# A change to a kernel

A Trainium2 kernel in Tile for eight cores. Each change is traced through the code before it is run; then its result is given, and at the end why.

## The inputs

From the reference program:

~~~python
kernel_name = 'mk_flamingo_gated_d1_seqx_r4_5b9086'
~~~

The reference program's inputs, by name, type and shape, before any split over the cores:

~~~text
x: bfloat16 [4, 512, 256]
ctx_1024: bfloat16 [4, 512, 256]
g_xattn: bfloat16 [1]
g_ffn: bfloat16 [1]
L0_xattn_Wq: bfloat16 [256, 256]
L0_xattn_bq: bfloat16 [256]
L0_xattn_Wk: bfloat16 [256, 256]
L0_xattn_bk: bfloat16 [256]
L0_xattn_Wv: bfloat16 [256, 256]
L0_xattn_bv: bfloat16 [256]
L0_xattn_Wo: bfloat16 [256, 256]
L0_xattn_bo: bfloat16 [256]
L0_ffn_q_node_w: bfloat16 [15, 256]
L0_ffn_q_node_b: bfloat16 [15]
L0_ffn_q_w1: bfloat16 [16, 256, 64]
L0_ffn_q_b1: bfloat16 [16, 64]
L0_ffn_q_w2: bfloat16 [16, 64, 256]
L0_ffn_q_b2: bfloat16 [16, 256]
L0_ffn_k_node_w: bfloat16 [15, 256]
L0_ffn_k_node_b: bfloat16 [15]
L0_ffn_k_w1: bfloat16 [16, 256, 64]
L0_ffn_k_b1: bfloat16 [16, 64]
L0_ffn_k_w2: bfloat16 [16, 64, 256]
L0_ffn_k_b2: bfloat16 [16, 256]
L0_ffn_v_node_w: bfloat16 [15, 256]
L0_ffn_v_node_b: bfloat16 [15]
L0_ffn_v_w1: bfloat16 [16, 256, 64]
L0_ffn_v_b1: bfloat16 [16, 64]
L0_ffn_v_w2: bfloat16 [16, 64, 256]
L0_ffn_v_b2: bfloat16 [16, 256]
~~~

## The kernel

This version passes the check below.

~~~python
from contextlib import ExitStack
import ml_dtypes
import numpy as np
import concourse.bass as bass
from concourse import mybir
from concourse.kernels.custom_comms.operand import DstId, get_peer_info, remote_transfer
from concourse.libnrt import PhysicalAddress, logical_to_physical_core_id
F32 = mybir.dt.float32
F16 = mybir.dt.float16
BF = mybir.dt.bfloat16
ACT = mybir.ActivationFunctionType
ALU = mybir.AluOpType
AX = mybir.AxisListType
BIG = 2.0**100
SHIFT = -16 * float(np.log(2.0))
NODE_POS = {"k": 0, "v": 32, "q": 64}
def input_shard_spec():
    b = ("core_a", "core_b")
    return {"x": (b, None, None), "ctx_1024": (b, None, None)}
def _tree_matrix():
    rows = np.zeros((16, 16), np.float32)
    for leaf in range(16):
        node = leaf + 15
        rights = 0
        while node > 0:
            parent = (node - 1) // 2
            right = node == 2 * parent + 2
            rows[parent, leaf] = 1.0 if right else -1.0
            rights += int(right)
            node = parent
        rows[15, leaf] = -rights
    return rows
def kernel(tc, ins, outs):
    nc = tc.nc
    out = outs[0]
    PE, V, S, G, SP = nc.tensor, nc.vector, nc.scalar, nc.gpsimd, nc.sync
    tree = _tree_matrix()
    bf = ml_dtypes.bfloat16
    def u16(m):
        return np.ascontiguousarray(m).view(np.uint16).reshape(128, -1)
    rm = np.zeros((128, 2), np.float32)
    for h in range(8):
        rm[16 * h : 16 * h + 16, h % 2] = 1.0
    c1 = np.concatenate([u16(np.eye(128).astype(bf)), u16(np.eye(128, dtype=np.float16)), u16(rm)], axis=1)
    c_1 = nc.inline_tensor(c1.view(bf), name="c_1")
    pl = np.zeros((128, 96), np.float16)
    nb = np.zeros((128, 2), bf)
    pm = np.zeros((96, 1024), bf)
    for n in NODE_POS.values():
        pl[n : n + 16, n : n + 16] = tree
        pl[n + 15, n + 16] = 1.0
        nb[n + 15] = 1.0
        pm[n : n + 16] = np.repeat(np.eye(16), 64, axis=1) * -BIG
    future = [np.arange(128)[:, None] > 2 * np.arange(64)[None, :] + p for p in range(2)]
    fm = (np.concatenate(future, axis=1) * -BIG).astype(bf)
    c2 = np.concatenate([u16(fm), u16(pl), u16(nb), u16(np.eye(128, dtype=np.float32))], axis=1)
    c_2 = nc.inline_tensor(c2.view(bf), name="c_2")
    c_pm = nc.inline_tensor(pm, name="c_pm")
    mk = np.zeros((2, 128, 256), np.float32)
    for p in range(2):
        mk[p] = np.where(np.arange(256)[None, :] <= 2 * np.arange(128)[:, None] + p, 0.0, -1e30)
    c_mask = nc.inline_tensor(mk, name="c_mask")
    with (
        tc.sbuf_pool(name="w", bufs=1) as W,
        tc.sbuf_pool(name="wk", bufs=2) as WK,
        tc.psum_pool(name="ps", bufs=3) as PS,
        tc.psum_pool(name="po", bufs=1) as PO,
    ):
        idle = W.tile([128, 512], BF, name="idle")
        warm = W.tile([128, 2], F32, name="warm")
        V.memset(warm[:], 0.0)
        V.memset(idle[:], 0.0)
        obank = PO.tile([128, 512], F32, name="obank")
        o_acc = obank[:, 0:272].rearrange("p (h d) -> p h d", h=16)
        V.memset(obank[:, 272:512], 0.0)
        par = V.snap(V.partition_id() % 2)
        kvpeer = W.tile([128, 2, 2, 256], F16, name="kvpeer")
        every = W.tile([128, 2, 8, 256], BF, name="every")
        def sb(shape, dt, name, src=None):
            t = W.tile(shape, dt, name=name)
            if src is not None:
                SP.dma_start(out=t[:], in_=src)
            return t
        wraw = {}
        def loadw(n, eng=SP):
            wraw[n] = W.tile([128, 2, 256], BF, name=n + "_raw")
            eng.dma_start(out=wraw[n][:], in_=ins["L0_xattn_" + n].rearrange("(t p) d -> p t d", p=128))
        S.activation(warm[:, 0:1], warm[:, 1:2], ACT.Exp)
        x2 = W.tile([128, 2, 512], BF, name="x2")
        S.dma_start(out=x2[:], in_=ins["x"][0].rearrange("(t q two) d -> q t (two d)", t=2, two=2))
        cs1 = sb([128, 260], BF, "cs1", c_1[:, :])
        idbf = cs1[:, 0:128]
        id16 = cs1[:, 128:256].bitcast(F16)
        rowm = cs1[:, 256:260].bitcast(F32)
        loadw("Wk")
        ctx_sb = W.tile([128, 4, 256], BF, name="ctx_sb")
        cv = ins["ctx_1024"][0].rearrange("(t p) d -> p t d", p=128)
        SP.dma_start(out=ctx_sb[:, 0:2], in_=cv[:, 0:2])
        loadw("Wq", S)
        bcb = W.tile([128, 4], BF, name="bcb")
        G.dma_start(out=bcb[:, 0:2], in_=ins["L0_xattn_bq"].rearrange("(t p) -> p t", p=128))
        G.dma_start(out=bcb[:, 2:4], in_=ins["L0_xattn_bk"].rearrange("(t p) -> p t", p=128))
        cs2 = sb([128, 482], BF, "cs2", c_2[:, :])
        pleaf = cs2[0:96, 128:224].bitcast(F16)
        nbc = cs2[0:96, 224:225]
        id32 = cs2[:, 226:482].bitcast(F32)
        loadw("Wv")
        SP.dma_start(out=ctx_sb[:, 2:4], in_=cv[:, 2:4])
        x_sb = W.tile([128, 2, 256], BF, name="x_sb")
        future = W.tile([128, 64], BF, name="future")
        nw_raw = W.tile([96, 256], BF, name="nw_raw")
        V.memset(nw_raw[:], 0.0)
        b2_s = W.tile([96, 3, 256], BF, name="b2_s")
        V.memset(b2_s[:], 0.0)
        V.memset(every[:, 0], 0.0)
        V.memset(every[:, 1, 0:4], 0.0)
        for r in range(4, 8, 2):
            S.copy(every[:, 1, r : r + 2], idle.rearrange("p (r d) -> p r d", r=2))
        w1, w2, w1raw = {}, {}, {}
        def load1(n):
            w1raw[n] = sb([128, 16, 128], BF, "w1r" + n, ins[f"L0_ffn_{n}_w1"].rearrange("l (p e) h -> p l (e h)", e=2))
            w1[n] = W.tile([128, 2, 16, 64], BF, name="w1" + n)
        def load2(n):
            w2[n] = sb([128, 8, 256], BF, "w2" + n, ins[f"L0_ffn_{n}_w2"].rearrange("(m l) h o -> (l h) m o", l=2))
        def loadb(i, n):
            o = NODE_POS[n]
            SP.dma_start(out=pm_s[o + 16 : o + 17, :], in_=ins[f"L0_ffn_{n}_b1"].rearrange("l h -> (l h)").unsqueeze(0))
            SP.dma_start(out=b2_s[o : o + 16, i, :], in_=ins[f"L0_ffn_{n}_b2"][:, :])
        bvb = sb([128, 256], BF, "bvb", ins["L0_xattn_bv"][:].unsqueeze(0).to_broadcast([128, 256]))
        gg = W.tile([128, 2], BF, name="gg")
        SP.dma_start(out=gg[:, 0:1], in_=ins["g_xattn"][:].unsqueeze(0).to_broadcast([128, 1]))
        loadw("Wo")
        bob = sb([128, 256], BF, "bob", ins["L0_xattn_bo"][:].unsqueeze(0).to_broadcast([128, 256]))
        load1("k")
        for n, o in NODE_POS.items():
            SP.dma_start(out=nw_raw[o : o + 15, :], in_=ins[f"L0_ffn_{n}_node_w"][:, :])
        load2("k")
        for n, o in NODE_POS.items():
            SP.dma_start(out=nbc[o : o + 15, :], in_=ins[f"L0_ffn_{n}_node_b"][:].unsqueeze(1))
        load1("v")
        pm_s = sb([96, 1024], BF, "pm_s", c_pm[:, :])
        loadb(0, "k")
        load2("v")
        loadb(1, "v")
        load1("q")
        load2("q")
        loadb(2, "q")
        SP.dma_start(out=gg[:, 1:2], in_=ins["g_ffn"][:].unsqueeze(0).to_broadcast([128, 1]))
        phalf = W.tile([128, 1], F32, name="phalf")
        G.memset(phalf[:], -0.5)
        shift = W.tile([128, 1], F32, name="shift")
        G.memset(shift[:], SHIFT)
        PT = [W.tile([128, 2 * t + 2, 16, 128], BF, name=f"PT{t}") for t in range(2)]
        for t in range(2):
            G.memset(PT[t][:, 2 * t + 1, :, 0:64], 0.0)
        V16 = W.tile([128, 4, 16, 17], F16, name="V16")
        nsel = W.tile([96, 2, 3, 128], F16, name="nsel")
        def ps(dt=F32, n=512):
            return PS.tile([128, n], dt, tag="m", name="m")
        def fill(n, w=128):
            for _ in range(n):
                PE.matmul(obank[:, 272 : 272 + w], lhsT=idle[:, 0:128], rhs=idle[:, 0:w], start=False, stop=True, skip_group_check=True)
        wT = {}
        def transw(n, copy):
            p = ps(BF, 1024)
            for dc in range(2):
                for oc in range(2):
                    PE.transpose(p[:, dc * 256 + oc * 128 : dc * 256 + (oc + 1) * 128], wraw[n][:, oc, dc * 128 : (dc + 1) * 128], idbf[:])
            wT[n] = W.tile([128, 2, 256], BF, name=n + "_T")
            copy(wT[n][:], p[:, 0:512].rearrange("p (a b) -> p a b", a=2))
        def layernorm(src, dst, t):
            st = WK.tile([128, 6], F32, name="st")
            ag = WK.tile([128, 2], F32, name="ag")
            rs = WK.tile([128, 1], F32, name="rs")
            V.bn_stats(st[:], src[:, t, :])
            V.bn_aggr(ag[:], st[:])
            V.tensor_scalar(rs[:], ag[:, 1:2], 1e-5, None, op0=ALU.add)
            G.tensor_tensor(rs[:], rs[:], phalf[:], op=ALU.pow)
            V.tensor_scalar(dst[:, t, :], src[:, t, :], ag[:, 0:1], rs[:, 0:1], op0=ALU.subtract, op1=ALU.mult)
        xn = W.tile([128, 2, 256], F16, name="xn")
        xst = W.tile([128, 2, 6], F32, name="xst")
        xag = W.tile([128, 2, 2], F32, name="xag")
        xrs = W.tile([128, 2], F32, name="xrs")
        bcol = W.tile([128, 4], F32, name="bcol")
        bqm = W.tile([128, 2, 2], F32, name="bqm")
        xnT = W.tile([128, 2, 256], F16, name="xnT")
        Q32 = W.tile([128, 2, 2, 256], F16, name="Q32")
        ctxT = W.tile([128, 2, 512], BF, name="ctxT")
        KT = W.tile([128, 2, 512], F16, name="KT")
        tg = W.tile([128, 2], F32, name="tg")
        xb = W.tile([128, 2, 256], F32, name="xb")
        tgbo = W.tile([128, 256], F32, name="tgbo")
        nbn = W.tile([96, 1], F32, name="nbn")
        def arrange(n, half):
            ls = slice(8 * half, 8 * half + 8)
            G.tensor_copy(w1[n][:, :, ls], w1raw[n][:, ls].rearrange("p l (e h) -> p e l h", e=2))
        def x_norm(t):
            xt = x2[:, t, bass.ds(par * 256, 256)]
            V.bn_stats(xst[:, t], xt)
            V.bn_aggr(xag[:, t], xst[:, t])
            V.tensor_scalar(xrs[:, t : t + 1], xag[:, t, 1:2], 1e-5, None, op0=ALU.add)
            G.tensor_tensor(xrs[:, t : t + 1], xrs[:, t : t + 1], phalf[:], op=ALU.pow)
        def x_apply(t):
            xt = x2[:, t, bass.ds(par * 256, 256)]
            V.tensor_scalar(xn[:, t, :], xt, xag[:, t, 0:1], xrs[:, t : t + 1], op0=ALU.subtract, op1=ALU.mult)
        def ctx_transpose(half):
            hs = slice(half * 256, half * 256 + 256)
            p = ps(BF, 1024)
            for dc in range(2):
                for t in range(2):
                    PE.transpose(p[:, dc * 256 + t * 128 : dc * 256 + (t + 1) * 128], ctx_sb[:, 2 * half + t, dc * 128 : (dc + 1) * 128], idbf[:])
            V.tensor_copy(ctxT[:, :, hs], p[:, 0:512].rearrange("p (a b) -> p a b", a=2))
        def keys(half, gs=(0, 1)):
            hs = slice(half * 256, half * 256 + 256)
            for g in gs:
                p = ps()
                for dc in range(2):
                    PE.matmul(p[:, 0:256], lhsT=wT["Wk"][:, dc, g * 128 : (g + 1) * 128], rhs=ctxT[:, dc, hs], start=dc == 0, stop=dc == 1)
                if half or g:
                    V.tensor_scalar(KT[:, g, hs], p[:, 0:256], bcol[:, 2 + g : 3 + g], None, op0=ALU.add)
                else:
                    S.activation(KT[:, g, hs], p[:, 0:256], ACT.Identity, bias=bcol[:, 2 + g : 3 + g])
        def qtrans(t):
            ts = slice(t * 128, (t + 1) * 128)
            p = ps(F16, 1024)
            for dc in range(2):
                PE.transpose(p[:, dc * 128 : (dc + 1) * 128], xn[:, t, dc * 128 : (dc + 1) * 128], id16[:])
            V.tensor_copy(xnT[:, :, ts], p[:, 0:256].rearrange("p (a b) -> p a b", a=2))
        def queries(t, g, on_act=False):
            ts = slice(t * 128, (t + 1) * 128)
            p = ps()
            for dc in range(2):
                PE.matmul(p[:, 0:128], lhsT=wT["Wq"][:, dc, g * 128 : (g + 1) * 128], rhs=xnT[:, dc, ts], start=dc == 0, stop=dc == 1)
            for hh in range(2):
                if on_act:
                    S.activation(Q32[:, g, hh, ts], p[:, 0:128], ACT.Identity, bias=bqm[:, hh, g : g + 1], scale=rowm[:, hh : hh + 1])
                else:
                    V.tensor_scalar(Q32[:, g, hh, ts], p[:, 0:128], bcol[:, g : g + 1], rowm[:, hh : hh + 1], op0=ALU.add, op1=ALU.mult)
        def vals(kbs):
            for kb in kbs:
                p = ps()
                for dc in range(2):
                    PE.matmul(p[:, 0:256], lhsT=ctxT[:, dc, kb * 128 : (kb + 1) * 128], rhs=wT["Wv"][:, dc, :], start=dc == 0, stop=dc == 1)
                V.tensor_tensor(V16[:, kb, :, 0:16], p[:, 0:256].rearrange("p (h d) -> p h d", h=16), bvb[:].rearrange("p (h d) -> p h d", h=16), op=ALU.add)
        idx = {"k": 0, "v": 1, "q": 2}
        O16 = W.tile([128, 2, 256], F16, name="O16")
        x1 = W.tile([128, 2, 256], F32, name="x1")
        z = W.tile([128, 2, 256], F32, name="z")
        zh = W.tile([128, 2, 2, 128], F16, name="zh")
        zl = W.tile([128, 2, 2, 128], F16, name="zl")
        sel = W.tile([96, 2, 128], F16, name="sel")
        nwT = W.tile([128, 2, 96], BF, name="nwT")
        def node_weights():
            p = ps(BF, 1024)
            nwv = nw_raw.rearrange("n (p e) -> n e p", e=2)
            for e in range(2):
                PE.transpose(p[:, e * 96 : (e + 1) * 96], nwv[:, e, :], idbf[0:96, 0:96])
            V.tensor_copy(nwT[:], p[:, 0:192].rearrange("p (a b) -> p a b", a=2))
        def heads(j):
            r, g, hh = j // 4, j // 2 % 2, j % 2
            return 8 * g + 2 * r + hh
        def score(t, kb, a, ST):
            q0 = 128 * t if kb < 2 * t + 1 else 128 * t + 64
            w = 128 * (t + 1) - q0
            diag = kb >= 2 * t
            s = ST.tile([128, 1024], F32, tag="st", name="st")
            for g in range(2):
                for i in range(2):
                    r = 2 * a + i
                    rs = slice(32 * r, 32 * r + 32)
                    c0 = i * 512 + g * 2 * w
                    PE.matmul(s[:, c0 : c0 + 2 * w], lhsT=KT[rs, g, kb * 128 : (kb + 1) * 128], rhs=Q32[rs, g, :, q0 : q0 + w], start=g == 0 or not diag, stop=not diag, skip_group_check=diag)
            halves = s.rearrange("p (i x) -> p i x", i=2)[:, :, 0 : 4 * w].rearrange("p i (h q) -> p i h q", h=4)
            for i in range(2 if diag else 0):
                PE.matmul(halves[:, i, :, 0:64], lhsT=idbf[:], rhs=future[:].unsqueeze(1).to_broadcast([128, 4, 64]), start=False, stop=True, skip_group_check=True)
            dst = PT[t][:, kb, 8 * a : 8 * a + 8, 128 - w : 128]
            S.activation(dst.rearrange("p (i h) q -> p i h q", i=2), halves, ACT.Exp, bias=shift[:, 0:1], scale=0.25)
        rcs = W.tile([128, 2, 16], F32, name="rcs")
        def normalize(t, o):
            V.reciprocal(rcs[:, t], o[:, :, 16])
            V.tensor_tensor(O16[:, t, :].rearrange("p (h d) -> p h d", h=16), o[:, :, 0:16], rcs[:, t].unsqueeze(2).to_broadcast([128, 16, 16]), op=ALU.mult)
        flag = W.tile([1, 1], mybir.dt.int32, name="flag")
        def guard():
            ge = WK.tile([128, 32], F32, name="ge")
            rv = rcs.rearrange("p t h -> p (t h)")
            V.tensor_scalar(ge[:], rv, 2.0**-110, None, op0=ALU.is_ge)
            V.scalar_tensor_tensor(ge[:], rv, 2.0**100, ge[:], op0=ALU.is_le, op1=ALU.mult)
            ok = WK.tile([128, 2], F32, name="ok")
            G.memset(ok[:, 1:2], 1.0)
            V.tensor_reduce(ok[:, 0:1], ge[:], axis=AX.X, op=ALU.min)
            yield
            p = ps()
            PE.matmul(p[0:1, 0:1], lhsT=ok[:, 0:1], rhs=ok[:, 1:2], start=True, stop=True)
            V.tensor_copy(flag[:], p[0:1, 0:1])
            yield
        def attend_with_max():
            masks = W.tile([128, 2, 256], F32, name="masks")
            S.dma_start(out=masks[:], in_=c_mask.rearrange("two q k -> q two k"))
            mask = W.tile([128, 256], F32, name="mask")
            V.tensor_copy(mask[:], masks[:, bass.ds(par, 1)].rearrange("q o k -> q (o k)"))
            quad = W.tile([128, 4], F32, name="quad")
            V.memset(quad[:], 0.0)
            for r in range(4):
                V.memset(quad[32 * r : 32 * r + 32, r : r + 1], 1.0)
            with tc.For_i(0, 16) as h:
                g, r, hh = h // 8, h % 8 // 2, h % 2
                qh = WK.tile([128, 256], F16, name="qh")
                qv = Q32.rearrange("p g h q -> p (g h) q")
                V.tensor_copy(qh[:], qv[:, bass.ds(g * 2 + hh, 1)].rearrange("p o q -> p (o q)"))
                m = WK.tile([128, 1], F32, name="mh")
                V.tensor_copy(m[:], quad[:, bass.ds(r, 1)])
                V.tensor_scalar(qh[:], qh[:], m[:, 0:1], None, op0=ALU.mult)
                kh = WK.tile([128, 512], F16, name="kh")
                V.tensor_copy(kh[:], KT[:, bass.ds(g, 1)].rearrange("p o k -> p (o k)"))
                vh = WK.tile([128, 4, 17], F16, name="vh")
                V.tensor_copy(vh[:], V16[:, :, bass.ds(h, 1)].rearrange("p k o d -> p k (o d)"))
                for t in range(2):
                    nk = 256 * (t + 1)
                    p = ps()
                    PE.matmul(p[:, 0:nk], lhsT=qh[:, t * 128 : (t + 1) * 128], rhs=kh[:, 0:nk], start=True, stop=True)
                    s = WK.tile([128, 512], F32, name="s")
                    if t:
                        V.tensor_copy(s[:, 0:256], p[:, 0:256])
                    V.tensor_tensor(s[:, nk - 256 : nk], p[:, nk - 256 : nk], mask[:], op=ALU.add)
                    mx = WK.tile([128, 1], F32, name="mx")
                    V.tensor_reduce(mx[:], s[:, 0:nk], axis=AX.X, op=ALU.max, negate=True)
                    nmx = WK.tile([128, 1], F32, name="nmx")
                    V.tensor_scalar(nmx[:], mx[:], 0.25, None, op0=ALU.mult)
                    P = WK.tile([128, 512], F16, name="P")
                    S.activation(P[:, 0:nk], s[:, 0:nk], ACT.Exp, bias=nmx[:, 0:1], scale=0.25)
                    pt = ps(F16, 1024)
                    for kb in range(nk // 128):
                        PE.transpose(pt[:, kb * 128 : (kb + 1) * 128], P[:, kb * 128 : (kb + 1) * 128], id16[:])
                    Pt = WK.tile([128, 512], F16, name="Pt")
                    S.copy(Pt[:, 0:nk], pt[:, 0:nk])
                    o = o_acc
                    for kb in range(nk // 128):
                        PE.matmul(o[:, 0, :], lhsT=Pt[:, kb * 128 : (kb + 1) * 128], rhs=vh[:, kb, :], start=kb == 0, stop=kb == nk // 128 - 1)
                    rc = WK.tile([128, 1], F32, name="rc")
                    V.reciprocal(rc[:], o[:, 0, 16:17])
                    V.tensor_scalar(O16[:, t, bass.ds(h * 16, 16)], o[:, 0, 0:16], rc[:, 0:1], None, op0=ALU.mult)
        def values(t, order):
            o = o_acc
            for n, kb in enumerate(order):
                for j in range(16):
                    PE.matmul(o[:, heads(j), :], lhsT=PT[t][:, kb, j, :], rhs=V16[:, kb, heads(j), :], start=n == 0 and j == 0, stop=n == len(order) - 1 and j == 15, skip_group_check=True)
                    if j % 8 == 7:
                        yield
            normalize(t, o)
            yield
        def project(t):
            yield 3
            OT = WK.tile([128, 2, 128], F16, name="OT")
            p = ps(F16, 1024)
            for dc in range(2):
                PE.transpose(p[:, dc * 128 : (dc + 1) * 128], O16[:, t, dc * 128 : (dc + 1) * 128], id16[:])
            V.tensor_copy(OT[:], p[:, 0:256].rearrange("p (a b) -> p a b", a=2))
            yield 2
            p = ps()
            for dc in range(2):
                PE.matmul(p[:, 0:256], lhsT=OT[:, dc, :], rhs=wT["Wo"][:, dc, :], start=dc == 0, stop=dc == 1)
            V.scalar_tensor_tensor(x1[:, t, :], p[:, 0:256], tg[:, 0:1], xb[:, t, :], op0=ALU.mult, op1=ALU.add)
            layernorm(x1, z, t)
            yield 9
            zv = z[:, t, :].rearrange("n (p e) -> n e p", e=2)
            p = ps()
            for e in range(2):
                PE.transpose(p[:, e * 128 : (e + 1) * 128], zv[:, e, :], id32[:])
            pz = p[:, 0:256].rearrange("p (a b) -> p a b", a=2)
            V.tensor_copy(zh[:, t], pz)
            V.tensor_tensor(zl[:, t], pz, zh[:, t], op=ALU.subtract)
            yield 3
            p = ps()
            for e in range(2):
                PE.matmul(p[0:96, 0:128], lhsT=nwT[:, e, :], rhs=zh[:, t, e, :], start=e == 0, stop=False)
            yield 2
            for e in range(2):
                PE.matmul(p[0:96, 0:128], lhsT=nwT[:, e, :], rhs=zl[:, t, e, :], start=False, stop=e == 1)
            bits = WK.tile([96, 128], F16, name="bits")
            V.tensor_scalar(bits[:], p[0:96, 0:128], nbn[:, 0:1], None, op0=ALU.is_ge)
            yield 2
            p = ps()
            PE.matmul(p[0:96, 0:128], lhsT=pleaf[:], rhs=bits[:], start=True, stop=True)
            for n, o in NODE_POS.items():
                V.tensor_scalar(nsel[o : o + 32, t, idx[n], :], p[o : o + 32, 0:128], 0.0, None, op0=ALU.not_equal)
            V.tensor_scalar(sel[:, t, :], p[0:96, 0:128], 0.0, None, op0=ALU.is_equal)
        KV2 = [W.tile([128, 2, 256], F16, name=f"KV2_{t}") for t in range(2)]
        Q2 = W.tile([128, 2, 2, 128], F16, name="Q2")
        evac = [0]
        def relu(dst, src):
            evac[0] += 1
            if evac[0] % 2:
                V.tensor_scalar(dst, src, 0.0, None, op0=ALU.max)
            else:
                S.activation(dst, src, ACT.Relu)
        hpool = []
        def hidden(n, t, hT):
            for half in range(2):
                p = hpool[0].tile([128, 512], F32, tag="h", name="h")
                for mm in range(4):
                    m = 4 * half + mm
                    sl = p[:, mm * 128 : (mm + 1) * 128]
                    for e in range(2):
                        PE.matmul(sl, lhsT=w1[n][:, e, 2 * m : 2 * m + 2, :].rearrange("p l h -> p (l h)"), rhs=zh[:, t, e, :], start=e == 0, stop=False)
                    PE.matmul(sl, lhsT=pm_s[:, m * 128 : (m + 1) * 128], rhs=nsel[:, t, idx[n], :], start=False, stop=True)
                    if mm == 3:
                        relu(hT[:, 4 * half : 4 * half + 4, :], p.rearrange("p (a b) -> p a b", a=4))
                    yield
        def leaves(n, t, hT):
            i = idx[n]
            p = ps()
            if n == "v":
                for m in range(8):
                    PE.matmul(p[:, 0:256], lhsT=hT[:, m, :], rhs=w2[n][:, m, :], start=m == 0, stop=False)
                    if m % 2:
                        yield
                PE.matmul(p[:, 0:256], lhsT=sel[:, t, :], rhs=b2_s[:, i, :], start=False, stop=True)
                V.tensor_copy(KV2[t][:, 1, :], p[:, 0:256])
            else:
                for oc in range(2):
                    sl = p[:, oc * 128 : (oc + 1) * 128]
                    for m in range(8):
                        PE.matmul(sl, lhsT=w2[n][:, m, oc * 128 : (oc + 1) * 128], rhs=hT[:, m, :], start=m == 0, stop=False)
                        if m % 4 == 3:
                            yield
                    PE.matmul(sl, lhsT=b2_s[:, i, oc * 128 : (oc + 1) * 128], rhs=sel[:, t, :], start=False, stop=True)
                if n == "k":
                    V.tensor_copy(KV2[t][:, 0, :], p[:, 0:256])
                else:
                    V.tensor_copy(Q2[:, t], p[:, 0:256].rearrange("p (a b) -> p a b", a=2))
        pend = [None]
        def second():
            if pend[0] is not None and next(pend[0], "end") == "end":
                pend[0] = None
        def pipeline(work, flush=True):
            for n, t, hT in work:
                g = hidden(n, t, hT)
                for c in range(8):
                    next(g)
                    if c == 7:
                        next(g, None)
                    yield
                    for _ in range(2 if c >= 4 else 0):
                        if pend[0] is not None:
                            second()
                            yield
                while pend[0] is not None:
                    second()
                    yield
                pend[0] = leaves(n, t, hT)
            while flush and pend[0] is not None:
                second()
                yield
        def new_hT():
            return WK.tile([128, 8, 128], F16, name="hT", bufs=6)
        def merge(main, side):
            for n in side:
                for _ in range(n):
                    next(main, None)
            for _ in main:
                pass
        fin = W.tile([128, 2, 256], BF, name="fin")
        hctx = ExitStack()
        with ExitStack() as comm:
            def send(to, mask_n, sem, src, dst_of):
                for arm in tc.SwitchCoreId([mybir.EngineType.Pool], n=128):
                    rank = arm.logical % 8
                    base = arm.logical - rank
                    peer = PhysicalAddress.from_phys(logical_to_physical_core_id(base + to(rank), arm.node_id_4, trn_type="TRN2"))
                    info = get_peer_info(arm.pa, peer)
                    eng = [e for e in range(16) if info.peer_dma_mask >> e & 1][:mask_n]
                    cc.remote_dma_fused(
                        [remote_transfer(dst_ids=[DstId(rid=peer.rid, pnc=peer.pnc)], dma_engine_mask=sum(1 << e for e in eng), remote_sem=cc.sems[sem].sem, src=src, dst=dst_of(rank))]
                    )
            with tc.manual_schedule(engines={mybir.EngineType.PE, mybir.EngineType.Activation, mybir.EngineType.DVE, mybir.EngineType.Pool}):
                fill(15, 240)
                transw("Wk", S.copy)
                x_norm(0)
                transw("Wq", S.copy)
                V.tensor_copy(bcol[:], bcb[:])
                for c in range(2):
                    V.tensor_scalar(bqm[:, c], bcol[:, 0:2], rowm[:, c : c + 1], None, op0=ALU.mult)
                ctx_transpose(0)
                x_norm(1)
                G.memset(V16[:, :, :, 16:17], 1.0)
                G.memset(nsel[:], 0.0)
                x_apply(0)
                fill(2)
                qtrans(0)
                transw("Wv", V.tensor_copy)
                keys(0, (0,))
                queries(0, 0)
                queries(0, 1, True)
                keys(0, (1,))
                V.tensor_copy(future[:], cs2[:, bass.ds(par * 64, 64)])
                x_apply(1)
                S.activation(tg[:, 0:1], gg[:, 0:1], ACT.Tanh)
                fill(4)
                with tc.psum_pool(name="st", bufs=2) as ST:
                    v0, v1 = values(0, [0, 1]), values(1, [0, 1, 2, 3])
                    pj = project(0)
                    def go(g, n=1):
                        for _ in range(n):
                            next(g, None)
                    score(0, 0, 0, ST)
                    score(0, 0, 1, ST)
                    qtrans(1)
                    fill(2)
                    ctx_transpose(1)
                    fill(2)
                    queries(1, 0)
                    queries(1, 1)
                    fill(2)
                    V.tensor_copy(x_sb[:], x2[:, :, bass.ds(par * 256, 256)])
                    G.tensor_scalar(tgbo[:], bob[:], tg[:, 0:1], None, op0=ALU.mult)
                    for t in range(2):
                        G.tensor_tensor(xb[:, t, :], tgbo[:], x_sb[:, t, :], op=ALU.add)
                    arrange("k", 0)
                    arrange("k", 1)
                    score(0, 1, 0, ST)
                    vals((0, 1))
                    score(0, 1, 1, ST)
                    keys(1)
                    go(v0, 2)
                    score(1, 0, 0, ST)
                    transw("Wo", V.tensor_copy)
                    fill(2)
                    score(1, 0, 1, ST)
                    go(v0, 3)
                    G.tensor_scalar(nbn[:], nbc, -1.0, None, op0=ALU.mult)
                    node_weights()
                    vals((2,))
                    fill(3)
                    score(1, 1, 0, ST)
                    go(pj, 2)
                    vals((3,))
                    fill(3)
                    go(pj)
                    cc = comm.enter_context(tc.collective(replica_groups=[list(range(8))], shared_outs=[kvpeer[:], every[:]], sems=4))
                    go(v1, 2)
                    score(1, 1, 1, ST)
                    fill(8)
                    score(1, 2, 0, ST)
                    fill(4)
                    go(v1, 2)
                    go(pj)
                    arrange("v", 0)
                    arrange("v", 1)
                    score(1, 2, 1, ST)
                    go(pj)
                    fill(4)
                    score(1, 3, 0, ST)
                    go(pj)
                    go(v1, 2)
                    score(1, 3, 1, ST)
                    go(pj)
                    go(v1, 3)
                H = hctx.enter_context(tc.psum_pool(name="h", bufs=4))
                hpool.append(H)
                p1, gd = project(1), guard()
                def before():
                    yield next(p1)
                    step = next(p1)
                    next(gd)
                    yield step
                    next(p1)
                    S.activation(tg[:, 1:2], gg[:, 1:2], ACT.Tanh)
                    arrange("q", 0)
                    arrange("q", 1)
                    yield 4
                    next(gd)
                hk, hv = new_hT(), new_hT()
                merge(pipeline([("k", 0, hk), ("v", 0, hv)], flush=False), before())
            safe = nc.values_load(flag[0:1, 0:1], min_val=0, max_val=128)
            with tc.If(safe < 128):
                attend_with_max()
                for t in range(2):
                    again = project(t)
                    for _ in range(8 if t == 0 else 3):
                        next(again, None)
                for g in (hidden("k", 0, hk), leaves("k", 0, hk), hidden("v", 0, hv)):
                    for _ in g:
                        pass
            with tc.manual_schedule(engines={mybir.EngineType.PE, mybir.EngineType.Activation, mybir.EngineType.DVE, mybir.EngineType.Pool}):
                def after():
                    yield 1
                    for _ in range(3):
                        yield next(p1, 0)
                merge(pipeline([("q", 0, new_hT())], flush=False), after())
                for _ in p1:
                    pass
                for _ in pipeline([("k", 1, new_hT()), ("v", 1, new_hT())]):
                    pass
            hctx.close()
            send(lambda r: r ^ 1, 16, 0, KV2[0][:], lambda r: kvpeer[:, 0])
            send(lambda r: r ^ 1, 16, 1, KV2[1][:], lambda r: kvpeer[:, 1])
            cc.wait_inc(cc.sems[0], 16, acquire=[kvpeer[:, 0]])
            cc.wait_inc(cc.sems[1], 16, acquire=[kvpeer[:, 1]])
            kv = [KV2[0][:], KV2[1][:], kvpeer[:, 0], kvpeer[:, 1]]
            def softmax2(t):
                p = ps()
                for j in range(4):
                    for oc in range(2):
                        PE.matmul(p[:, j * 128 : (j + 1) * 128], lhsT=Q2[:, t, oc, :], rhs=kv[j][:, 0, oc * 128 : (oc + 1) * 128], start=oc == 0, stop=oc == 1)
                mx = WK.tile([128, 1], F32, name="mx2")
                V.tensor_reduce(mx[:], p[:], axis=AX.X, op=ALU.max, negate=True)
                nmx = WK.tile([128, 1], F32, name="nmx2")
                V.tensor_scalar(nmx[:], mx[:], 0.0625, None, op0=ALU.mult)
                P2 = WK.tile([128, 512], F16, name="P2")
                den = WK.tile([128, 1], F32, name="den2")
                S.activation(P2[:], p[:], ACT.Exp, bias=nmx[:, 0:1], scale=0.0625, accum_out=den[:, 0:1])
                yield
                pt = ps(F16, 1024)
                for j in range(4):
                    PE.transpose(pt[:, j * 128 : (j + 1) * 128], P2[:, j * 128 : (j + 1) * 128], id16[:])
                PT2 = WK.tile([128, 512], F16, name="PT2")
                for hh in range(2):
                    hs = slice(hh * 256, (hh + 1) * 256)
                    (V.tensor_copy if hh else S.copy)(PT2[:, hs], pt[:, hs])
                rs = WK.tile([128, 1], F32, name="rs2")
                V.reciprocal(rs[:], den[:])
                rt = WK.tile([128, 1], F32, name="rt2")
                V.tensor_tensor(rt[:], rs[:], tg[:, 1:2], op=ALU.mult)
                yield
                po = ps()
                for j in range(4):
                    PE.matmul(po[:, 0:256], lhsT=PT2[:, j * 128 : (j + 1) * 128], rhs=kv[j][:, 1, :], start=j == 0, stop=j == 3)
                V.scalar_tensor_tensor(fin[:, t, :], po[:, 0:256], rt[:, 0:1], x1[:, t, :], op0=ALU.mult, op1=ALU.add)
                yield
            with tc.manual_schedule(engines={mybir.EngineType.PE}), tc.psum_pool(name="h2", bufs=2) as H:
                hpool[0] = H
                s0, s1 = softmax2(0), softmax2(1)
                next(s0)
                for _ in pipeline([("q", 1, new_hT())]):
                    pass
                next(s1)
                next(s0)
                next(s0)
                next(s1)
                next(s1)
            ov = out.rearrange("b (t q two) d -> t q b (two d)", t=2, two=2)
            for t in range(2):
                send(lambda r: 0, 8, 2 + t, fin[:, t, :], lambda r: every[:, t, r, :])
            ov = out.rearrange("b (t q two) d -> t q b (two d)", t=2, two=2)
            for t in range(2):
                for arm in tc.SwitchCoreId([mybir.EngineType.Pool], n=128):
                    if arm.logical % 8 == 0:
                        cc.wait_inc(cc.sems[2 + t], 64, acquire=[every[:, t]])
                SP.dma_start(out=ov[t], in_=every[:, t].rearrange("q (b two) d -> q b (two d)", two=2))
~~~

## The check

Each version is built for the chip and then run in the instruction-level simulator with its race detector on. The run must end, and the outputs must be finite and agree with the reference within bounds. A version can fail by a data race, a semaphore race, a deadlock, NaN or inf, wrong values, a read of memory that it has not written, or a refusal by the build. The simulator fills memory that was never written with NaN and refuses most reads of bytes that still belong to an earlier tile. Tile gives a tile its slot at its first write; tiles of one tag take their slots in the order in which the code first writes them, while other ready work may be reordered; a deadlock over slots is found when the kernel is built.

## Change 1, to the kernel above

~~~diff
--- before.py
+++ after.py
@@ -154,7 +154,7 @@
         for t in range(2):
             G.memset(PT[t][:, 2 * t + 1, :, 0:64], 0.0)
         V16 = W.tile([128, 4, 16, 17], F16, name="V16")
-        nsel = W.tile([96, 2, 3, 128], F16, name="nsel")
+        nsel = W.tile([96, 2, 128], F16, name="nsel")
         def ps(dt=F32, n=512):
             return PS.tile([128, n], dt, tag="m", name="m")
         def fill(n, w=128):
@@ -260,21 +260,23 @@
             r, g, hh = j // 4, j // 2 % 2, j % 2
             return 8 * g + 2 * r + hh
         def score(t, kb, a, ST):
-            q0 = 128 * t if kb < 2 * t + 1 else 128 * t + 64
-            w = 128 * (t + 1) - q0
             diag = kb >= 2 * t
+            w = 64 if kb == 2 * t + 1 else 128
+            n = 256 // w
+            q0 = 128 * (t + 1) - w
             s = ST.tile([128, 1024], F32, tag="st", name="st")
-            for g in range(2):
-                for i in range(2):
-                    r = 2 * a + i
-                    rs = slice(32 * r, 32 * r + 32)
-                    c0 = i * 512 + g * 2 * w
-                    PE.matmul(s[:, c0 : c0 + 2 * w], lhsT=KT[rs, g, kb * 128 : (kb + 1) * 128], rhs=Q32[rs, g, :, q0 : q0 + w], start=g == 0 or not diag, stop=not diag, skip_group_check=diag)
-            halves = s.rearrange("p (i x) -> p i x", i=2)[:, :, 0 : 4 * w].rearrange("p i (h q) -> p i h q", h=4)
-            for i in range(2 if diag else 0):
-                PE.matmul(halves[:, i, :, 0:64], lhsT=idbf[:], rhs=future[:].unsqueeze(1).to_broadcast([128, 4, 64]), start=False, stop=True, skip_group_check=True)
-            dst = PT[t][:, kb, 8 * a : 8 * a + 8, 128 - w : 128]
-            S.activation(dst.rearrange("p (i h) q -> p i h q", i=2), halves, ACT.Exp, bias=shift[:, 0:1], scale=0.25)
+            for i in range(n // 2):
+                for g in range(2):
+                    for c in range(2):
+                        r = 2 * a + c * n // 2 + i
+                        rs = slice(32 * r, 32 * r + 32)
+                        c0 = (r - 2 * a) * 4 * w + g * 2 * w
+                        PE.matmul(s[:, c0 : c0 + 2 * w], lhsT=KT[rs, g, kb * 128 : (kb + 1) * 128], rhs=Q32[rs, g, :, q0 : q0 + w], start=i + g == 0 or not diag, stop=not diag, skip_group_check=diag)
+            halves = s.rearrange("p (c h q) -> p c h q", c=2, q=w)
+            for c in range(2 if diag else 0):
+                PE.matmul(halves[:, c, :, 0:64], lhsT=idbf[:], rhs=future[:].unsqueeze(1).to_broadcast([128, 512 // w, 64]), start=False, stop=True, skip_group_check=True)
+            dst = PT[t][:, kb, 8 * a : 8 * a + 1024 // w, 128 - w : 128]
+            S.activation(dst, s.rearrange("p (h q) -> p h q", q=w), ACT.Exp, bias=shift[:, 0:1], scale=0.25)
         rcs = W.tile([128, 2, 16], F32, name="rcs")
         def normalize(t, o):
             V.reciprocal(rcs[:, t], o[:, :, 16])
@@ -381,8 +383,7 @@
             yield 2
             p = ps()
             PE.matmul(p[0:96, 0:128], lhsT=pleaf[:], rhs=bits[:], start=True, stop=True)
-            for n, o in NODE_POS.items():
-                V.tensor_scalar(nsel[o : o + 32, t, idx[n], :], p[o : o + 32, 0:128], 0.0, None, op0=ALU.not_equal)
+            V.tensor_scalar(nsel[:, t, :], p[0:96, 0:128], 0.0, None, op0=ALU.not_equal)
             V.tensor_scalar(sel[:, t, :], p[0:96, 0:128], 0.0, None, op0=ALU.is_equal)
         KV2 = [W.tile([128, 2, 256], F16, name=f"KV2_{t}") for t in range(2)]
         Q2 = W.tile([128, 2, 2, 128], F16, name="Q2")
@@ -395,6 +396,7 @@
                 S.activation(dst, src, ACT.Relu)
         hpool = []
         def hidden(n, t, hT):
+            o = NODE_POS[n]
             for half in range(2):
                 p = hpool[0].tile([128, 512], F32, tag="h", name="h")
                 for mm in range(4):
@@ -402,7 +404,7 @@
                     sl = p[:, mm * 128 : (mm + 1) * 128]
                     for e in range(2):
                         PE.matmul(sl, lhsT=w1[n][:, e, 2 * m : 2 * m + 2, :].rearrange("p l h -> p (l h)"), rhs=zh[:, t, e, :], start=e == 0, stop=False)
-                    PE.matmul(sl, lhsT=pm_s[:, m * 128 : (m + 1) * 128], rhs=nsel[:, t, idx[n], :], start=False, stop=True)
+                    PE.matmul(sl, lhsT=pm_s[o : o + 32, m * 128 : (m + 1) * 128], rhs=nsel[o : o + 32, t, :], start=False, stop=True)
                     if mm == 3:
                         relu(hT[:, 4 * half : 4 * half + 4, :], p.rearrange("p (a b) -> p a b", a=4))
                     yield
@@ -480,19 +482,18 @@
                 V.tensor_copy(bcol[:], bcb[:])
                 for c in range(2):
                     V.tensor_scalar(bqm[:, c], bcol[:, 0:2], rowm[:, c : c + 1], None, op0=ALU.mult)
+                V.bn_stats(xst[:, 1], x2[:, 1, bass.ds(par * 256, 256)])
+                x_apply(0)
                 ctx_transpose(0)
-                x_norm(1)
-                G.memset(V16[:, :, :, 16:17], 1.0)
-                G.memset(nsel[:], 0.0)
-                x_apply(0)
-                fill(2)
                 qtrans(0)
                 transw("Wv", V.tensor_copy)
+                V.tensor_copy(future[:], cs2[:, bass.ds(par * 64, 64)])
                 keys(0, (0,))
                 queries(0, 0)
                 queries(0, 1, True)
                 keys(0, (1,))
-                V.tensor_copy(future[:], cs2[:, bass.ds(par * 64, 64)])
+                x_norm(1)
+                G.memset(V16[:, :, :, 16:17], 1.0)
                 x_apply(1)
                 S.activation(tg[:, 0:1], gg[:, 0:1], ACT.Tanh)
                 fill(4)
@@ -505,11 +506,12 @@
                     score(0, 0, 0, ST)
                     score(0, 0, 1, ST)
                     qtrans(1)
+                    vals((0, 1))
                     fill(2)
-                    ctx_transpose(1)
-                    fill(2)
+                    score(0, 1, 0, ST)
                     queries(1, 0)
                     queries(1, 1)
+                    ctx_transpose(1)
                     fill(2)
                     V.tensor_copy(x_sb[:], x2[:, :, bass.ds(par * 256, 256)])
                     G.tensor_scalar(tgbo[:], bob[:], tg[:, 0:1], None, op0=ALU.mult)
@@ -517,18 +519,14 @@
                         G.tensor_tensor(xb[:, t, :], tgbo[:], x_sb[:, t, :], op=ALU.add)
                     arrange("k", 0)
                     arrange("k", 1)
-                    score(0, 1, 0, ST)
-                    vals((0, 1))
-                    score(0, 1, 1, ST)
-                    keys(1)
                     go(v0, 2)
                     score(1, 0, 0, ST)
+                    keys(1)
                     transw("Wo", V.tensor_copy)
                     fill(2)
                     score(1, 0, 1, ST)
                     go(v0, 3)
                     G.tensor_scalar(nbn[:], nbc, -1.0, None, op0=ALU.mult)
-                    node_weights()
                     vals((2,))
                     fill(3)
                     score(1, 1, 0, ST)
@@ -537,22 +535,21 @@
                     fill(3)
                     go(pj)
                     cc = comm.enter_context(tc.collective(replica_groups=[list(range(8))], shared_outs=[kvpeer[:], every[:]], sems=4))
+                    score(1, 1, 1, ST)
                     go(v1, 2)
-                    score(1, 1, 1, ST)
-                    fill(8)
+                    node_weights()
+                    fill(4)
                     score(1, 2, 0, ST)
-                    fill(4)
-                    go(v1, 2)
+                    fill(6)
                     go(pj)
                     arrange("v", 0)
                     arrange("v", 1)
                     score(1, 2, 1, ST)
+                    go(v1, 2)
                     go(pj)
-                    fill(4)
+                    go(pj)
                     score(1, 3, 0, ST)
-                    go(pj)
                     go(v1, 2)
-                    score(1, 3, 1, ST)
                     go(pj)
                     go(v1, 3)
                 H = hctx.enter_context(tc.psum_pool(name="h", bufs=4))
~~~

### Trace

1. The hunks, in the diff's order.
   - `nsel` shrinks from `[96, 2, 3, 128]` to `[96, 2, 128]` F16.
   - `score` is rewritten: loops i, g, c; new `w`, `n`, `q0`, `c0`; `s` (tag "st", 1024 F32 = two banks) is filled densely; one call with `w` = 64 covers 16 heads.
   - `project` writes `nsel[:, t, :]` in one op.
   - `hidden` contracts `pm_s` and `nsel` over `o : o + 32` only.
   - The prologue moves `x_norm(1)`, `x_apply(0)`, the `future` copy and the V16 memset, drops `G.memset(nsel[:], 0.0)` and `fill(2)`, and adds a `V.bn_stats(xst[:, 1], ...)`.
   - The attention section moves `vals((0, 1))`, `score(0, 1, 0)`, `ctx_transpose(1)`, `keys(1)`, `node_weights()` and the `go` calls. `score(0, 1, 1)` and `score(1, 3, 1)` go.

2. `nsel`: is any byte read that is not written, now that the memset is gone? `V.tensor_scalar(nsel[:, t, :], p[0:96, 0:128], ...)` writes all 96 partitions and 128 columns for each t. The matmul with `pleaf` writes all 96 rows of `p`. Rows o+17 to o+31 come from zero columns of `pl`, so they are 0. Row o+16 comes from `pl[n + 15, n + 16] = 1.0` and bit 15, which is 0 >= -1, so it is 1. Fully written, with the right values.

3. `hidden`: does K = 32 keep the sum? For "v", o = 32: `pm_s[32:64]` holds sixteen -BIG rows, the b1 row at 48 and zeros. The old product had zeros in the other nodes' blocks, so the value is unchanged. Both operands start at 0, 32 or 64, which are legal row positions. The two K = 128 matmuls before it and the next `sl` use every row group, so they share rows with this one and do not run as separate row tiles beside it. This closes on the shared rows.

4. `score` with `w` = 128, say t=0, kb=0, a=0: n = 2, i only 0, r = c, c0 = 512c + 256g. Row tile 0 fills bank 0 and row tile 1 fills bank 1, with start at g = 0 in each. For a = 1, r = 2 and 3, again one row tile per bank. dst takes heads 8a to 8a+8. Same as before.

5. `score` with `w` = 64, t=0, kb=1, a=0: n = 4, q0 = 64, and r = 2c + i, c0 = 256r + 128g. The issue order is:
   - i=0, g=0: r0 to columns 0-127 (bank 0, start), r2 to 512-639 (bank 1, start).
   - i=0, g=1: r0 to 128-255, r2 to 640-767.
   - i=1, g=0: r1 to 256-383 (bank 0), r3 to 768-895 (bank 1).
   - i=1, g=1: r1 to 384-511, r3 to 896-1023.
   Head j = 4r + 2g + hh sits at 64j, which is the order `values` reads through `heads(j)`. Only the first matmul of each bank has start, so no later one clears another's bits; clear bits make the rest overwrite. The mask matmul adds 8 x 64 = 512 columns to each bank. The dst is `PT[t][:, kb, 0:16, 64:128]`, and columns 0:64 keep the zero memset. Values and flags are right, and the removed `a` = 1 calls are covered.

6. Same place: may two row tiles write one bank at once? Bank 0 gets r0 (partitions 0-31 of `KT`) and then r1 (partitions 32-63); bank 1 gets r2 and then r3. In the old code `c0 = i * 512 + g * 2 * w` with `r = 2 * a + i` gave each bank a single row tile per `s`. The sequence here is r0, r2, r0, r2, r1, r3, r1, r3. Between the last r0 write and the first r1 write to bank 0 stands only one r2 matmul, on another row tile and another bank. The Trainium skill's TensorE page states that matmuls on distinct row groups run concurrently, with starts about 4 ns apart, so r0's 128 columns are still streaming when r1 starts.

7. Does something order them? The PSUM page states that different row tiles may not access one bank at the same time, that software must order them, and that the collision was measured as error 1004 at four or more columns; these write 128. TensorE queue order does not suffice across row tiles, and Tile adds no semaphore between two TensorE instructions that write one tile. No `fill` or other K = 128 matmul stands between i = 0 and i = 1. The first full-array matmul is the mask, after all eight. The suspicion stays open.

8. Prologue. `x_apply(0)` reads `xrs[:, 0]` from `x_norm(0)`, issued earlier. The added bn_stats writes `xst[:, 1]`, which `x_norm(1)` rewrites on the same engine before its bn_aggr reads it. The `future` copy reads `cs2`, whose load precedes it, and comes before the first score. The V16 ones are written before `go(v0, 2)`. Each order is covered by tracked dependencies.

9. Attention section. `vals((0, 1))` needs `wT["Wv"]`, half 0 of `ctxT` and `bvb`, all earlier. `keys(1)` follows `ctx_transpose(1)` and precedes `score(1, 2, 0)`. `v1` gets 2+2+2+3 = 9 steps, its need, each kb after its scores: kb 1 after `score(1, 1, 1)`, kb 3 after `score(1, 3, 0)`. `v0` gets 5 and ends before `v1` starts `obank`. `pj` gets 2+1+1+2+1 = 7, and `node_weights()` comes before its fifth step, which reads `nwT`.

10. Slots: every moved helper takes its "m" tiles one at a time and evacuates each before the next take; "st" has two slots, each freed by its Exp. No cycle is formed, and SBUF use falls.

11. Weighing. Data, flags, order of generators and initialisation all close. The one fault left is in `score(0, 1, 0, ST)`, repeated in `score(1, 3, 0, ST)`: row tiles 0 and 1 in one bank, 2 and 3 in the other, with nothing between that orders them. A PSUM bank conflict is the forecast failure. The uncertainty is whether the simulator's detector treats two matmuls of one queue as unordered across row tiles; if it takes queue order, the numbers come out right.

Verdict before the run: it fails with a data race (chance of passing: 42 in 100).

### Result

The version failed with a data race.

~~~text
concourse.bass_interp.WorkerRaceCondition: Worker process crashed during simulation: 1 (exit code 1), 2 (exit code 1), 3 (exit code 1), 4 (exit code 1), 5 (exit code 1), 6 (exit code 1), 7 (exit code 1), 8 (exit code 1)
Worker 1 raised bass_rust.PsumBankConflict: PSUM bank conflict (core 0): PE WRITE(st_340) and the earlier PE WRITE(st_340) both use PSUM bank 4, partitions 0-31, and nothing orders them: the earlier instruction is PE instruction #136 and engine PE is only synchronized with PE instructions through #102. PSUM collision: two Tensor Engine matmuls from different row tiles (stationary operands at SBUF partitions 0 and 32, tiling mode 32x128) write the same PSUM bank quadrant (partitions 0-127 and 0-127) without ordering. The PE array runs different row tiles of one tiling mode concurrently; on trn2 [cut]
Prior Instruction I-343 :  PE Matmult out=[dt.float32@st_340_set+128:[[1024, 128], [1, 128]]] in=[dt.float16@Q32_200_set+576:[[1024, 32], [256, 2], [1, 64]], dt.float16@KT_202_set+640:[[1024, 32], [1, 128]]] start_tensor_calc=False stop_tensor_calc=False tile_size=(32, 128) tile_position=(0, 0) ldweights=False  layer=timed_kernel
Current Instruction I-345 :  PE Matmult out=[dt.float32@st_340_set+256:[[1024, 128], [1, 128]]] in=[dt.float16@Q32_200_set+32832:[[1024, 32], [256, 2], [1, 64]], dt.float16@KT_202_set+32896:[[1024, 32], [1, 128]]] start_tensor_calc=False stop_tensor_calc=False tile_size=(32, 128) tile_position=(32, 0) ldweights=False  layer=timed_kernel
Prior Instruction Traceback:
File "kernel.py", line 511, in kernel
score(0, 1, 0, ST)
File "kernel.py", line 274, in score
PE.matmul(s[:, c0 : c0 + 2 * w], lhsT=KT[rs, g, kb * 128 : (kb + 1) * 128], rhs=Q32[rs, g, :, q0 : q0 + w], start=i + g == 0 or not diag, stop=not diag, skip_group_check=diag)
~~~

## Trying a fix

Steps 6 and 7 found this. With `w` = 64, I-343 is r0 at columns 128-255 and I-345 is r1 at 256-383 of bank 4, row tiles (0, 0) and (32, 0). The wait behind #102 predates #136. A repair keeping 16-head scores can put a completion wait between i = 0 and i = 1, in both banks.

~~~diff
--- before.py
+++ after.py
@@ -267,4 +267,7 @@
             s = ST.tile([128, 1024], F32, tag="st", name="st")
             for i in range(n // 2):
+                if i:
+                    seen = WK.tile([1, 2, 1], F32, name="seen")
+                    V.tensor_copy(seen[:], s.rearrange("p (c x) -> p c x", c=2)[0:1, :, 255:256])
                 for g in range(2):
                     for c in range(2):
@@ -272,5 +275,5 @@
                         rs = slice(32 * r, 32 * r + 32)
                         c0 = (r - 2 * a) * 4 * w + g * 2 * w
-                        PE.matmul(s[:, c0 : c0 + 2 * w], lhsT=KT[rs, g, kb * 128 : (kb + 1) * 128], rhs=Q32[rs, g, :, q0 : q0 + w], start=i + g == 0 or not diag, stop=not diag, skip_group_check=diag)
+                        PE.matmul(s[:, c0 : c0 + 2 * w], lhsT=KT[rs, g, kb * 128 : (kb + 1) * 128], rhs=Q32[rs, g, :, q0 : q0 + w], start=i + g == 0 or not diag, stop=True, skip_group_check=diag)
             halves = s.rearrange("p (c h q) -> p c h q", c=2, q=w)
             for c in range(2 if diag else 0):
~~~

The Vector copy reads columns 255 and 767, which the last r0 and r2 matmuls wrote, so it waits for both. Tile serializes two engines on one bank, so r1 and then r3 wait for the copy. `stop=True` leaves the written-bits alone, as `fill` shows inside `values`. The risks are that bank tracking misses the disjoint columns, or that a later fault was hidden; both look modest. Chance of passing: 80 in 100.

The patched version passed the check.

The run confirms that the `seen` copy orders row tile 0 before 1 and 2 before 3 in `score(0, 1, 0, ST)` and `score(1, 3, 0, ST)`; the patched version was not run on a chip. The fault is cured, and 16-head scores stay. The overlap of i = 0 with i = 1 is given up, and the copy holds the Vector queue. Whether `stop=True` was needed is not shown, since no run tested it alone.

## Why change 1 failed

The rule comes from the Trainium skill's PSUM page: on trn2, TensorE writes from different row tiles of one tiling mode may not meet in one bank and quadrant, and software must order them.

Before the change, `c0 = i * 512 + g * 2 * w` with `r = 2 * a + i` kept one row tile to each bank of a tile, and the next user of the slot waited for its Exp. A chip is exposed too, as that page measured error 1004 for such pairs at four or more fp32 columns.

The trace in hindsight. Step 6 decided it with the order of the eight matmuls, and step 7 supplied the rule and found nothing ordering the pair. Step 11's doubt, whether the detector takes one PE queue as an order across row tiles, is settled: it does not. The recount agrees: 5 steps for `v0`, 9 for `v1`, 7 for `pj`, 512 mask columns per bank. The narrowed `nsel`, the K = 32 product in `hidden`, the prologue moves and the dense 16-head tile stay in the patched version, which passed.

To carry over. When a change packs several row-tiled matmuls (K = 32 here) into one PSUM tile, list for each 2 KiB bank which SBUF partitions its stationary operands start at. Two different row tiles of one tiling mode in one bank and quadrant need something that orders them, since their place in the TensorE queue does not.
